# Causal cross-attention layer with layer norm and a routed expert feed-forward

A Trainium2 kernel in raw Bass, and a series of changes to it. Each change is traced through the code, then its result is given.

The kernel runs in phases that pass most intermediates through DRAM scratch tensors. `project` normalises the input and forms queries, keys and values in chunks of 512 tokens, splitting operands into high and low parts so that products keep precision. `attend` loops over 16 pairs of batch and head group: the tensor engine issues score chunks for row maxima, scores, values and sums, the scalar engine takes exponentials, gpsimd masks diagonal tiles and divides, and the vector engine reduces maxima and inverts denominators. `dispatch` and `expand` apply the output projection, the controller and the experts. Each engine runs its own queue, and within a phase the cross-engine order comes from counted semaphores.

## The inputs

The reference program's inputs, by name, type and shape:

~~~text
x: float32 [4, 1024, 512]
ctx_1024: float32 [4, 1024, 512]
L0_xattn_Wq: float32 [512, 512]
L0_xattn_Wk: float32 [512, 512]
L0_xattn_Wv: float32 [512, 512]
L0_xattn_bv: float32 [512]
L0_xattn_Wo: float32 [512, 512]
L0_xattn_bo: float32 [512]
L0_ffn_controller: float32 [512, 32, 4]
L0_ffn_f1: float32 [512, 32, 4, 32]
L0_ffn_bias: float32 [32, 4, 32]
L0_ffn_f2: float32 [32, 4, 32, 512]
~~~

## The kernel

This version passes the check below. Parts that the changes do not touch are left out, as marked.

~~~python
from contextlib import ExitStack
import concourse.bass as bass
from concourse import mybir
F32 = mybir.dt.float32
F32R = mybir.dt.float32r
BF16 = mybir.dt.bfloat16
ALU = mybir.AluOpType
ACT = mybir.ActivationFunctionType
AX = mybir.AxisListType
P = 128
B, S, D = 4, 1024, 512
H, HD = 16, 32
HG = 4
NG = H // HG
T = B * S
CH = 512
NCH = T // CH
KD = D // P
TT = CH // P
E, ES = 32, 4
NE = E * ES
F = 32
GT = E
NGR = T // GT
E4 = NE // 4
EPS = 1e-5
SCALE = float(HD) ** -0.5
MASKED = -1e30
class Plan:
    pass
def scratch(nc):
    m = Plan()
    m.q_hi = nc.dram_tensor("q_hi", (NG, P, T), F32).ap()
    m.q_lo = nc.dram_tensor("q_lo", (NG, P, T), F32).ap()
    m.k_hi = nc.dram_tensor("k_hi", (NG, P, T), F32).ap()
    m.k_lo = nc.dram_tensor("k_lo", (NG, P, T), F32).ap()
    m.v = nc.dram_tensor("v_rows", (T, D), F32).ap()
    m.o = nc.dram_tensor("o_t", (NG, P, T), F32).ap()
    m.pick = nc.dram_tensor("pick_rows", (T // P, NE, P), F32).ap()
    m.x2 = nc.dram_tensor("x_mid", (T, D), F32).ap()
    return m
def held(eng, value):
    return value if isinstance(value, int) else eng.snap(value)
def project(nc, a, m):
    with ExitStack() as ctx:
        def sb(name, shape, dt):
            return ctx.enter_context(nc.sbuf_tensor(name, shape, dt))
        def sem(name):
            return ctx.enter_context(nc.semaphore(name))
# ... lines 50 to 70 left out
        r0 = sb("r0", [P, TT], F32)
        r1 = sb("r1", [P, TT], F32)
        r2 = sb("r2", [P, TT], F32)
        rstd = sb("rstd", [P, TT], F32)
        gate = sb("gate", [P, 1], F32)
        bank = ctx.enter_context(nc.psum_tensor("p1_bank", [P, 8, 512], F32))
        w_in = sem("w_in")
        w_split = sem("w_split")
        x_loaded = sem("x_loaded")
        c_loaded = sem("c_loaded")
        c_hi_done = sem("c_hi_done")
        c_lo_done = sem("c_lo_done")
        chain = sem("chain")
        sd_ready = sem("sd_ready")
# ... lines 85 to 96 left out
        GPC = 16
        APC = 12
        CHAIN = 8
        with nc.Block() as block:
            @block.sync
            def _(sp):
                for i, w in enumerate((a.wq_t, a.wk_t, a.wv_t)):
                    sp.dma_start(w_raw[:, i], w.rearrange("(k p) n -> p k n", p=P)).then_inc(w_in, 16)
                sp.dma_start(ident[:], a.ident).then_inc(w_in, 16)
                sp.dma_start(bv_row[:], a.bv.unsqueeze(0).broadcast_to([P, D])).then_inc(w_in, 16)
                sp.dma_start(x_in[:], xr[0]).then_inc(x_loaded, 16)
                sp.dma_start(c_in[:], cr[0]).then_inc(c_loaded, 16)
                def body(c, last):
                    cur, nxt = held(sp, c), held(sp, c + 1)
                    x_free, k_done = held(sp, c * TT + TT), held(sp, c * GPC + 8)
                    v_done, q_done = held(sp, c * GPC + 12), held(sp, c * GPC + 16)
                    if not last:
                        sp.wait_ge(xn_ready, x_free)
                        sp.dma_start(x_in[:], xr[nxt]).then_inc(x_loaded, 16)
                        sp.wait_ge(c_lo_done, nxt)
                        sp.dma_start(c_in[:], cr[nxt]).then_inc(c_loaded, 16)
                    sp.wait_ge(lo_done, k_done)
                    sp.dma_start(by_chunk["k_hi"][cur], k_hi[:].bitcast(F32)).then_inc(k_stored, 16)
                    sp.dma_start(by_chunk["k_lo"][cur], k_lo[:].bitcast(F32)).then_inc(k_stored, 16)
                    sp.wait_ge(lo_done, v_done)
                    sp.dma_start(vr[cur], v_out[:]).then_inc(v_stored, 16)
                    sp.wait_ge(lo_done, q_done)
                    sp.dma_start(by_chunk["q_hi"][cur], q_hi[:].bitcast(F32)).then_inc(q_stored, 16)
                    sp.dma_start(by_chunk["q_lo"][cur], q_lo[:].bitcast(F32)).then_inc(q_stored, 16)
                with sp.Fori(0, NCH - 1) as c:
                    body(c, False)
                body(NCH - 1, True)
                sp.wait_ge(k_stored, 32 * NCH)
                sp.wait_ge(v_stored, 16 * NCH)
                sp.wait_ge(q_stored, 32 * NCH)
            @block.scalar
            def _(act):
                act.wait_ge(w_in, 80)
                for i in range(3):
                    act.copy(w_hi[:, i], w_raw[:, i]).then_inc(w_split, 1)
                def next_chunk_sd(c):
                    act.wait_ge(chain, c * CHAIN + 3)
                    act.activation(sd[:], ve[:], ACT.Sqrt).then_inc(sd_ready, 1)
                def next_chunk_hi(c, first):
                    act.wait_ge(c_loaded, 16 * c + 16)
                    if not first:
                        act.wait_ge(filled, (c - 1) * GPC + 12)
                    act.copy(c_hi[:], c_in[:]).then_inc(c_hi_done, 1)
                next_chunk_sd(0)
                next_chunk_hi(0, True)
                def body(c, first, last):
                    for k in range(KD):
                        act.wait_ge(filled, c * GPC + k + 1)
                        act.copy(t_hi[:, k], bank[:, k]).then_inc(hi_done, 1)
                    for g in range(NG):
                        act.wait_ge(filled, c * GPC + 4 + g + 1)
                        if not first and g == 0:
                            act.wait_ge(k_stored, 32 * c)
                        act.copy(k_hi[:, g], bank[:, 4 + g]).then_inc(hi_done, 1)
                    if not last:
                        next_chunk_sd(c + 1)
                        next_chunk_hi(c + 1, False)
                    for g in range(NG):
                        act.wait_ge(filled, c * GPC + 12 + g + 1)
                        if not first and g == 0:
                            act.wait_ge(q_stored, 32 * c)
                        act.copy(q_hi[:, g], bank[:, 4 + g]).then_inc(hi_done, 1)
                body(0, True, False)
                with act.Fori(1, NCH - 1) as c:
                    body(c, False, False)
                body(NCH - 1, False, True)
            @block.vector
            def _(dve):
# ... lines 170 to 179 left out
                def ln_apply(c, t, first):
                    if not first and t == 0:
                        dve.wait_ge(filled, (c - 1) * GPC + 4)
                    dve.tensor_scalar(xn[:, t], x_in[:, t], mv[:, t, 0:1], rstd[:, t:t + 1],
                                      ALU.subtract, ALU.mult).then_inc(xn_ready, 1)
                def ctx_lo(c, first):
                    dve.wait_ge(c_hi_done, c + 1)
                    dve.tensor_tensor(c_lo[:], c_in[:], c_hi[:].bitcast(F32), ALU.subtract).then_inc(c_lo_done, 1)
                def stats_all(c):
                    dve.wait_ge(x_loaded, 16 * c + 16)
# ... lines 190 to 196 left out
                    link(c, 3, dve.tensor_scalar(ve[:], mv[:, :, 1], EPS, None, ALU.add))
                stats_all(0)
                ln_rstd(0, 4)
                for t in range(TT):
                    ln_apply(0, t, True)
                ctx_lo(0, True)
                dve.wait_ge(w_split, 3)
                for i in range(3):
                    dve.tensor_tensor(w_lo[:, i], w_raw[:, i], w_hi[:, i].bitcast(F32), ALU.subtract).then_inc(w_split, 1)
                def body(c, first, last):
                    for k in range(KD):
                        dve.wait_ge(hi_done, c * APC + k + 1)
                        dve.tensor_tensor(t_lo[:, k], bank[:, k], t_hi[:, k].bitcast(F32),
                                          ALU.subtract).then_inc(lo_done, 1)
                    for g in range(NG):
                        dve.wait_ge(hi_done, c * APC + 4 + g + 1)
                        dve.tensor_tensor(k_lo[:, g], bank[:, 4 + g], k_hi[:, g].bitcast(F32),
                                          ALU.subtract).then_inc(lo_done, 1)
                    if not last:
                        stats_all(c + 1)
                    for t in range(TT):
                        dve.wait_ge(filled, c * GPC + 8 + t + 1)
                        if not first and t == 0:
                            dve.wait_ge(v_stored, 16 * c)
                        dve.tensor_tensor(v_out[:, t], bank[:, t], bv_row[:], ALU.add).then_inc(lo_done, 1)
                        if not last and t == 0:
                            ln_rstd(c + 1, 4)
                        if not last:
                            ln_apply(c + 1, t, False)
                    if not last:
                        ctx_lo(c + 1, False)
                    for g in range(NG):
                        dve.wait_ge(hi_done, c * APC + 8 + g + 1)
                        dve.tensor_tensor(q_lo[:, g], bank[:, 4 + g], q_hi[:, g].bitcast(F32),
                                          ALU.subtract).then_inc(lo_done, 1)
                body(0, True, False)
                with dve.Fori(1, NCH - 1) as c:
                    body(c, False, False)
                body(NCH - 1, False, True)
            @block.tensor
            def _(pe):
                pe.wait_ge(w_in, 80)
                pe.wait_ge(w_split, 6)
                def split_product(out, lhs, rhs):
                    for k in range(KD):
                        (lh, ll), (rh, rl) = lhs(k), rhs(k)
                        pe.matmul(out, lh, rh, start=(k == 0), stop=False)
                        pe.matmul(out, lh, rl, start=False, stop=False)
                        mm = pe.matmul(out, ll, rh, start=False, stop=(k == KD - 1))
                    mm.then_inc(filled, 1)
                def body(c, first):
                    pe.wait_ge(xn_ready, c * TT + TT)
                    for k in range(KD):
                        if not first:
                            pe.wait_ge(lo_done, (c - 1) * GPC + 8 + k + 1)
                        for t in range(TT):
                            mm = pe.transpose(bank[:, k, t * P:(t + 1) * P], xn[:, t, k * P:(k + 1) * P], ident[:])
                        mm.then_inc(filled, 1)
                    pe.wait_ge(c_lo_done, c + 1)
                    for g in range(NG):
                        if not first:
                            pe.wait_ge(lo_done, (c - 1) * GPC + 12 + g + 1)
                        split_product(bank[:, 4 + g],
                                      lambda k: [w[:, 1, k, g * P:(g + 1) * P] for w in (w_hi, w_lo)],
                                      lambda k: [c_hi[:, k], c_lo[:, k]])
                    for t in range(TT):
                        pe.wait_ge(lo_done, c * GPC + t + 1)
                        split_product(bank[:, t],
                                      lambda k: [x[:, k, t * P:(t + 1) * P] for x in (c_hi, c_lo)],
                                      lambda k: [w_hi[:, 2, k], w_lo[:, 2, k]])
                    for g in range(NG):
                        pe.wait_ge(lo_done, c * GPC + 4 + g + 1)
                        split_product(bank[:, 4 + g],
                                      lambda k: [w[:, 0, k, g * P:(g + 1) * P] for w in (w_hi, w_lo)],
                                      lambda k: [t_hi[:, k], t_lo[:, k]])
                body(0, True)
                with pe.Fori(1, NCH) as c:
                    body(c, False)
def attend(nc, a, m):
    NIT = B * NG
    ST = S // P
    SLOTS = 3
    R = 3 * HD
    STEPS = [(0, 0), (0, 3), (0, 1), (0, 2)] + [(1, j) for j in (4, 0, 5, 1, 6, 2, 7, 3)]
    NS = len(STEPS)
    WIDTH = [CH * (sh + 1) - max(CH * sh, P * j) for sh, j in STEPS]
    DIAG = [k for k, (sh, j) in enumerate(STEPS) if P * j >= CH * sh]
    CHUNKS = []
# ... lines 285 to 290 left out
    NC = len(CHUNKS)
    MAX_STEPS = 9
    LOADS = 7 * 16
    DUE = [NC * sum(WIDTH[:k]) // sum(WIDTH[:MAX_STEPS]) for k in range(MAX_STEPS + 1)]
    RP = 8
    RW = CH // RP
    AFTER = {6 + 3 * q: q for q in range(RP)}
    with ExitStack() as ctx:
        def sb(name, shape, dt):
            return ctx.enter_context(nc.sbuf_tensor(name, shape, dt))
        def sem(name):
            return ctx.enter_context(nc.semaphore(name))
# ... lines 303 to 305 left out
        pt = sb("p_t", [P, 2, HG, CH], F32)
        mask_f = sb("mask_f", [P, 2, P], F32)
        mask_st = sb("mask_st", [P, 2, P], BF16)
        ident = sb("ident2", [P, P], F32)
        ident_b = sb("ident_b", [P, P], BF16)
        ones = sb("ones", [P, HD], F32)
        mx_a = sb("mx_a", [P, HG * ST], F32)
        mx_b = sb("mx_b", [P, HG * ST], F32)
        mx = sb("mx", [P, HG * ST], F32)
        m_row = sb("m_row", [HG * ST, P], F32R)
        o_sb = sb("o_sb", [P, 2, CH], F32)
        d_sb = sb("d_sb", [P, 2, CH], F32)
        r_sb = sb("r_sb", [P, 2, CH], F32)
        o_n = sb("o_n", [P, 2, CH], F32)
        bank = ctx.enter_context(nc.psum_tensor("p2_bank", [P, 8, 512], F32))
        MX, OB, DB = 4, 6, 7
        const_in = sem("const_in")
        const_ready = sem("const_ready")
        loaded = [sem(f"loaded{i}") for i in range(SLOTS)]
        scored = sem("scored")
        exp_done = sem("exp_done")
        masked = sem("masked")
        step_done = sem("step_done")
        mx_filled = sem("mx_filled")
        mx_read = sem("mx_read")
# ... lines 331 to 338 left out
        def load(eng, it, slot):
            b, g = it // NG, it % NG
            for stack, parts in ((ks[slot], (m.k_hi, m.k_lo, m.k_hi)), (qs[slot], (m.q_hi, m.q_hi, m.q_lo))):
                for r, part in enumerate(parts):
                    src = part.rearrange("g (h p) (b s) -> b g p h s", p=HD, b=B)[b, g]
                    eng.dma_start(stack[r * HD:(r + 1) * HD].bitcast(F32), src).then_inc(loaded[slot], 16)
            src = m.v.rearrange("(b t p) (g n) -> b g p t n", b=B, p=P, g=NG)[b, g]
            eng.dma_start(vt[slot][:], src).then_inc(loaded[slot], 16)
        with nc.Block() as block:
            @block.sync
            def _(sp):
                sp.dma_start(mask_f[:], a.mask_st.rearrange("v s t -> s v t")).then_inc(const_in, 16)
                sp.dma_start(ident[:], a.ident).then_inc(const_in, 16)
                load(sp, 0, 0)
                load(sp, 1, 1)
# ... lines 354 to 357 left out
                def store(it, half, n):
                    sp.wait_ge(divided, n)
                    sp.dma_start(m.o.rearrange("g p (b s) -> b g p s", b=B)[it // NG, it % NG][:, half * CH:(half + 1) * CH],
                                 o_n[:, half]).then_inc(o_stored[half], 16)
                def body(it, slot, first, last, more):
                    prev = held(sp, it - 1)
                    ahead = held(sp, it + 2)
                    steps, two_it = held(sp, it * NS), held(sp, it * 2)
                    this_half, place_at = held(sp, it * 2 - 1), held(sp, it + 2)
                    if more:
                        if not first:
                            sp.wait_ge(step_done, steps)
                        load(sp, ahead, (slot + 2) % SLOTS)
                    if not first:
                        store(prev, 0, this_half)
                        store(prev, 1, two_it)
                    if not last:
                        place_max(place_at, (slot + 1) % SLOTS)
# ... lines 376 to 385 left out
                    sp.wait_ge(o_stored[half], 16 * NIT)
            @block.gpsimd
            def _(pool):
                pool.wait_ge(const_in, 32)
                pool.tensor_copy(ident_b[:], ident[:]).then_inc(const_ready, 1)
                pool.tensor_copy(mask_st[:], mask_f[:]).then_inc(const_ready, 1)
                def mask(it, k):
                    first_tile = STEPS[k][1] == 0
                    e0 = ident[:, 0:1]
                    for h in range(HG):
                        pool.wait_ge(exp_done, (it * NS + k) * HG + h + 1)
                        pool.tensor_tensor(pt[:, k % 2, h, 0:1], e0, e0, ALU.mult if first_tile else ALU.subtract)
                        part = pt[:, k % 2, h, 1:P]
                        pool.affine_select(part, part, [[1, P - 1]], ALU.is_ge, 0.0, base=0,
                                           channel_multiplier=-1).then_inc(masked, 1)
                def divide(it, half, first):
                    pool.wait_ge(inverted, (it * 2 + half) * RP + RP)
                    if not first:
                        pool.wait_ge(o_stored[half], it * 16)
                    pool.tensor_tensor(o_n[:, half], o_sb[:, half], r_sb[:, half], ALU.mult).then_inc(divided, 1)
                def body(it, first, second):
                    for k in DIAG:
                        mask(it, k)
                        if k == 0 and not first:
                            divide(it - 1, 0, second)
                        if k == 8 and not first:
                            divide(it - 1, 1, second)
                body(0, True, False)
                body(1, False, True)
                with pool.Fori(2, NIT) as it:
                    body(it, False, False)
                divide(NIT - 1, 0, False)
                divide(NIT - 1, 1, False)
            @block.vector
            def _(dve):
                dve.memset(ones[:], 1.0).then_inc(const_ready, 1)
                dve.memset(mx_b[:], -3e38).then_inc(const_ready, 1)
                for i in range(SLOTS):
                    dve.memset(ks[i][R:R + 1].bitcast(F32), 1.0).then_inc(const_ready, 1)
                dve.wait_ge(const_ready, 7)
                def invert(hf, half, q, first):
                    if q == 0:
                        dve.wait_ge(o_read, hf * 2 + 2)
                        if not first:
                            dve.wait_ge(divided, hf - 1)
                    dve.reciprocal(r_sb[:, half, q * RW:(q + 1) * RW], d_sb[:, half, q * RW:(q + 1) * RW]
                                   ).then_inc(inverted, 1)
                def maxima(it, first, older, older_first):
                    for n, (h, i, t0, w, diag) in enumerate(CHUNKS):
                        if n == 0 and not first:
                            dve.wait_ge(mx_ready, it)
                        dve.wait_ge(mx_filled, it * NC + n + 1)
                        to = mx_a if t0 == 0 else mx_b
                        dve.tensor_reduce(to[:, h * ST + i:h * ST + i + 1], bank[:, MX + n % 2, 0:w], AX.X,
                                          ALU.max).then_inc(mx_read, 1)
                        if n in AFTER and older:
                            invert(it * 2 - 3, 1, AFTER[n], older_first)
                    dve.wait_ge(mx_read, it * NC + NC)
                    if not first:
                        dve.wait_ge(mx_turned, it)
# ... lines 446 to 458 left out
            def _(act):
                def negate(it, first):
                    act.wait_ge(mx_turned, it + 1)
                    if not first:
                        act.wait_ge(m_placed, it * 16)
                    act.activation(m_row[:], bank[0:HG * ST, MX, 0:P], ACT.Copy, scale=-1.0).then_inc(m_row_ready, 1)
                def take(it, half, first):
                    act.wait_ge(step_done, it * NS + (4 if half == 0 else NS))
                    if not first:
                        act.wait_ge(divided, it * 2 + half - 1)
                    act.copy(o_sb[:, half], bank[:, OB]).then_inc(o_read, 1)
                    act.copy(d_sb[:, half], bank[:, DB]).then_inc(o_read, 1)
                def body(it, first, last):
                    for k, (sh, j) in enumerate(STEPS):
                        w = CH * (sh + 1) - max(CH * sh, P * j)
                        for h in range(HG):
                            act.wait_ge(scored, (it * NS + k) * HG + h + 1)
                            if h == 0 and not (first and k < 2):
                                act.wait_ge(step_done, it * NS + k - 1)
                            act.activation(pt[:, k % 2, h, 0:w], bank[:, h, 0:w], ACT.Exp,
                                           scale=SCALE).then_inc(exp_done, 1)
                        if k == 0 and not first:
                            take(it - 1, 1, False) if not isinstance(it, int) or it > 1 else take(0, 1, True)
                        if k == 4:
                            take(it, 0, first)
                        if k == MAX_STEPS and not last:
                            negate(it + 1, False)
                negate(0, True)
                body(0, True, False)
                body(1, False, False)
                with act.Fori(2, NIT - 1) as it:
                    body(it, False, False)
                body(NIT - 1, False, True)
                take(NIT - 1, 1, False)
            @block.tensor
            def _(pe):
                pe.wait_ge(const_ready, 7)
                def chunk(it, n, slot, first):
                    h, i, t0, w, diag = CHUNKS[n]
                    if n == 0 and not first:
                        pe.wait_ge(m_row_ready, it)
                    if not (first and n < 2):
                        pe.wait_ge(mx_read, it * NC + n - 1)
                    out = bank[:, MX + n % 2, 0:w]
                    mm = pe.matmul(out, qs[slot][0:R, h, i * P:(i + 1) * P], ks[slot][0:R, h, t0:t0 + w],
                                   start=True, stop=not diag)
                    if diag:
                        mm = pe.matmul(bank[:, MX + n % 2, w - P:w], ident_b[:], mask_st[:, 1 if i == 0 else 0],
                                       start=False, stop=True)
                    mm.then_inc(mx_filled, 1)
                def turn(it):
                    pe.wait_ge(mx_ready, it + 1)
                    pe.transpose(bank[0:HG * ST, MX, 0:P], mx[:], ident[:]).then_inc(mx_turned, 1)
                def scores(it, k, slot, first, heads):
                    sh, j = STEPS[k]
                    s0 = max(CH * sh, P * j)
                    w = CH * (sh + 1) - s0
                    if k == 0 and heads[0] == 0:
                        pe.wait_ge(m_placed, it * 16 + 16)
                    for h in heads:
                        if not (first and k == 0):
                            pe.wait_ge(exp_done, (it * NS + k - 1) * HG + h + 1)
                        pe.matmul(bank[:, h, 0:w], ks[slot][0:R + 1, h, j * P:(j + 1) * P],
                                  qs[slot][0:R + 1, h, s0:s0 + w], start=True, stop=True).then_inc(scored, 1)
                def values(it, k, slot, first):
                    sh, j = STEPS[k]
                    s0 = max(CH * sh, P * j)
                    w = CH * (sh + 1) - s0
                    c0 = s0 - CH * sh
                    if k in (0, 4) and not (first and k == 0):
                        pe.wait_ge(o_read, (it * 2 + sh) * 2)
                    for h in range(HG):
                        if k in DIAG:
                            pe.wait_ge(masked, (it * len(DIAG) + DIAG.index(k)) * HG + h + 1)
                        else:
                            pe.wait_ge(exp_done, (it * NS + k) * HG + h + 1)
                        pe.matmul(bank[h * HD:(h + 1) * HD, OB, c0:c0 + w], vt[slot][:, j, h * HD:(h + 1) * HD],
                                  pt[:, k % 2, h, 0:w], start=(k in (0, 4)), stop=(k in (3, NS - 1)),
                                  tile_position=(0, h * HD), skip_group_check=True)
                def sums(k):
                    sh, j = STEPS[k]
                    c0 = max(0, P * j - CH * sh)
                    w = CH - c0
                    for h in range(HG):
                        mm = pe.matmul(bank[h * HD:(h + 1) * HD, DB, c0:c0 + w], ones[:],
                                       pt[:, k % 2, h, 0:w], start=(k in (0, 4)), stop=(k in (3, NS - 1)),
                                       tile_position=(0, h * HD), skip_group_check=True)
                    mm.then_inc(step_done, 1)
                def body(it, slot, first, last, load_count):
                    nslot = (slot + 1) % SLOTS
                    for k in range(NS):
                        due = []
                        if not last:
                            if k == 0:
                                pe.wait_ge(loaded[nslot], load_count)
                            if k < MAX_STEPS:
                                due = list(range(DUE[k], DUE[k + 1]))
                        def some(parts_left):
                            for _ in range(-(-len(due) // parts_left)):
                                chunk(it + 1, due.pop(0), nslot, False)
                        nxt = (it, k + 1, slot) if k < NS - 1 else None if last else (it + 1, 0, nslot)
                        if nxt:
                            scores(*nxt, False, (0, 1))
                        some(4)
                        if nxt:
                            scores(*nxt, False, (2, 3))
                        if k == MAX_STEPS and not last:
                            turn(it + 1)
                        some(3)
                        values(it, k, slot, first)
                        some(2)
                        sums(k)
                        some(1)
                pe.wait_ge(loaded[0], LOADS)
                for n in range(NC):
                    chunk(0, n, 0, True)
                turn(0)
                scores(0, 0, 0, True, range(HG))
                body(0, 0, True, False, LOADS)
                with pe.Fori(0, (NIT - 4) // SLOTS) as g:
                    for u in range(SLOTS):
                        body(g * SLOTS + (1 + u), (1 + u) % SLOTS, False, False,
                             (g + (2 + u) // SLOTS + 1) * LOADS)
                for it in range(NIT - 3, NIT):
                    body(it, it % SLOTS, False, it == NIT - 1, ((it + 1) // SLOTS + 1) * LOADS)
def dispatch(nc, a, m, inner):
    NT = S // P
    GB = S // GT
    GQ = P // GT
    CHAIN = 7
    with ExitStack() as ctx:
        def sb(name, shape, dt):
            return ctx.enter_context(nc.sbuf_tensor(name, shape, dt))
        def sem(name):
            return ctx.enter_context(nc.semaphore(name))
# ... lines 594 to 625 left out
        bank = ctx.enter_context(nc.psum_tensor("p3_bank", [P, 8, 512], F32))
        A, TB, LB, DB, EB, FB = 0, 2, 3, 4, 5, (7, 4)
# ... lines 628 to 661 left out
        with nc.Block() as block:
            @block.sync
            def _(sp):
                for dst, src in ((wo_raw, a.wo_t.rearrange("(k p) n -> p k n", p=P)),
                                 (ident[:], a.ident), (ctl[:], a.controller.rearrange("(k p) n -> p k n", p=P)),
                                 (bo_row[:], a.bo.unsqueeze(0).broadcast_to([P, D])),
                                 (tie[:], a.tie_row.unsqueeze(0).broadcast_to([P, GT])),
                                 (blocks[:], a.block_cols), (bias[:], a.bias_col)):
                    sp.dma_start(dst, src).then_inc(const_in, 16)
                def load(i, n, first):
                    tile, free = held(sp, i), held(sp, i - 1)
                    if not (first and n < 2):
                        sp.wait_ge(o_lo_done, free)
                    sp.dma_start(o_raw[:, n % 2], o_src[tile]).then_inc(o_loaded[n % 2], 16)
                    if not (first and n < 2):
                        sp.wait_ge(x2_done, free)
                    sp.dma_start(xb[:, n % 2], x_src[tile]).then_inc(x_loaded[n % 2], 16)
                load(0, 0, True)
                load(1, 1, True)
                sp.dma_start(f1[:], a.f1.rearrange("(k p) n -> p k n", p=P)).then_inc(f1_in, 16)
                for n in range(2, NT):
                    load(n, n, True)
                with sp.Fori(1, B) as b:
                    for n in range(NT):
                        load(b * NT + n, n, False)
# ... lines 687 to 690 left out
            @block.gpsimd
            def _(pool):
                pool.wait_ge(const_in, 16 * 7)
                def o_part(b, n):
                    pool.wait_ge(o_hi_done, b * NT + n + 1)
                    pool.tensor_tensor(o_lo[:, n % 2], o_raw[:, n % 2], o_hi[:, n % 2].bitcast(F32),
                                       ALU.subtract).then_inc(o_lo_done, 1)
                def x_part(b, n):
                    pool.wait_ge(x_loaded[n % 2], (b * (NT // 2) + n // 2) * 16 + 16)
                    pool.tensor_tensor(xb[:, n % 2], xb[:, n % 2], bo_row[:], ALU.add).then_inc(xb_done, 1)
                def body(b, first, last):
                    for n in range(NT):
                        i = b * NT + n
                        if n < NT - 1 or not last:
                            o_part(b + (n + 1) // NT, (n + 1) % NT)
                            x_part(b + (n + 1) // NT, (n + 1) % NT)
                        pool.wait_ge(xn_hi_done, i + 1)
                        if not (first and n < 2):
                            pool.wait_ge(gathered, (i - 1) * KD)
                        pool.tensor_tensor(xn_lo[:, n % 2], xn[:], xn_hi[:, n % 2].bitcast(F32),
                                           ALU.subtract).then_inc(xn_lo_done, 1)
                o_part(0, 0)
                x_part(0, 0)
                body(0, True, False)
                with pool.Fori(1, B - 1) as b:
                    body(b, False, False)
                body(B - 1, False, True)
# ... lines 718 to 945 left out
def expand(nc, a, m, inner):
    GB = S // GT
    NT = S // P
    GQ = P // GT
    RING = 4
    STAGE = 8
    AHEAD = 3
    COMBINE = 5
    NDMA = 16
    with ExitStack() as ctx:
        def sb(name, shape, dt):
            return ctx.enter_context(nc.sbuf_tensor(name, shape, dt))
        def sem(name):
            return ctx.enter_context(nc.semaphore(name))
# ... lines 960 to 970 left out
        bank = ctx.enter_context(nc.psum_tensor("p4_bank", [P, 8, 512], F32))
# ... lines 972 to 993 left out
        JL = E4 // NDMA
        with nc.Block() as block:
# ... lines 996 to 1029 left out
            def _(pool):
                pool.wait_ge(c_in, 16)
                def prepare(b, j, first):
                    if j % 2 == 0:
                        if j == 0:
                            pool.wait_ge(in_lo_done, b + 1)
                        if not (first and j < 4):
                            pool.wait_ge(made, b * E4 + j - 2)
                        src = values[:, b, j:j + 2].unsqueeze(2).broadcast_to([P, 2, 4, GB])
                        pool.tensor_tensor(d_lo[:, j // 2 % 2], src,
                                           blocks[:].unsqueeze(1).unsqueeze(3).broadcast_to([P, 2, 4, GB]),
                                           ALU.mult).then_inc(d_lo_done, 1)
                    else:
                        pool.wait_ge(w_hi_done, b * E4 + j + 1)
                        pool.tensor_tensor(w_lo[:, j % RING], f2[:, j], w_hi[:, j % RING].bitcast(F32),
                                           ALU.subtract).then_inc(w_lo_p, 1)
                for j in range(E4):
                    prepare(0, j, True)
                with pool.Fori(1, B) as b:
                    for j in range(E4):
                        prepare(b, j, False)
            @block.scalar
            def _(act):
                def prepare(b, j, first):
                    if j == 0:
                        if not first:
                            act.wait_ge(d_hi_done, b * (E4 // 2))
                            act.wait_ge(in_lo_done, b)
                        act.copy(in_hi[:], values[:, b]).then_inc(in_hi_done, 1)
                    if first and j % JL == 0:
                        act.wait_ge(f2_in[j // JL], 16)
                    if not (first and j < RING):
                        act.wait_ge(made, b * E4 + j - RING + 1)
                        if j % 2 == 0:
                            act.wait_ge(w_lo_v, b * (E4 // 2) + j // 2 - 1)
                        else:
                            act.wait_ge(w_lo_p, b * (E4 // 2) + j // 2 - 1)
                    act.copy(w_hi[:, j % RING], f2[:, j]).then_inc(w_hi_done, 1)
                def body(b, first, last):
                    for j in range(E4):
                        nj = j + AHEAD
                        if nj < E4:
                            prepare(b, nj, first)
                        elif not last:
                            prepare(b + 1, nj - E4, False)
                        if j % 2 == 0:
                            act.wait_ge(made, b * E4 + j + 1)
                            if not (first and j < STAGE):
                                act.wait_ge(moved[j % STAGE], (b * (E4 // STAGE) + j // STAGE) * 16)
                            act.copy(stage[:, j % STAGE], bank[:, j % RING]).then_inc(staged_a, 1)
                for j in range(AHEAD):
                    prepare(0, j, True)
                body(0, True, False)
                with act.Fori(1, B - 1) as b:
                    body(b, False, False)
                body(B - 1, False, True)
            @block.vector
            def _(dve):
                dve.wait_ge(c_in, 16)
                def prepare(b, j, first):
                    if j % 2 == 0:
                        if j == 0:
                            dve.wait_ge(in_hi_done, b + 1)
                            dve.tensor_tensor(values[:, b], values[:, b], in_hi[:].bitcast(F32),
                                              ALU.subtract).then_inc(in_lo_done, 1)
                        if not (first and j < 4):
                            dve.wait_ge(made, b * E4 + j - 2)
                        src = in_hi[:, j:j + 2].bitcast(F32).unsqueeze(2).broadcast_to([P, 2, 4, GB])
                        dve.tensor_tensor(d_hi[:, j // 2 % 2], src,
                                          blocks[:].unsqueeze(1).unsqueeze(3).broadcast_to([P, 2, 4, GB]),
                                          ALU.mult).then_inc(d_hi_done, 1)
                        dve.wait_ge(w_hi_done, b * E4 + j + 1)
                        dve.tensor_tensor(w_lo[:, j % RING], f2[:, j], w_hi[:, j % RING].bitcast(F32),
                                          ALU.subtract).then_inc(w_lo_v, 1)
                def add(b):
                    dve.wait_ge(x_in, b * NT * 16)
                    for n in range(NT):
                        dve.wait_ge(summed, (b - 1) * NT + n + 1)
                        dve.tensor_tensor(x2[:, n], bank[:, RING + n % RING], x2[:, n], ALU.add).then_inc(added, 1)
                def body(b, first, last):
                    for j in range(E4):
                        nj = j + AHEAD
                        if nj < E4:
                            prepare(b, nj, first)
                        elif not last:
                            prepare(b + 1, nj - E4, False)
                        if j % 2 == 1:
                            dve.wait_ge(made, b * E4 + j + 1)
                            if not (first and j < STAGE):
                                dve.wait_ge(moved[j % STAGE], (b * (E4 // STAGE) + j // STAGE) * 16)
                            dve.tensor_copy(stage[:, j % STAGE], bank[:, j % RING]).then_inc(staged_v, 1)
                        if j == COMBINE and not first:
                            add(b)
                for j in range(AHEAD):
                    prepare(0, j, True)
                body(0, True, False)
                with dve.Fori(1, B - 1) as b:
                    body(b, False, False)
                body(B - 1, False, True)
                add(B)
            @block.tensor
            def _(pe):
                def make(b, j, first):
# ... lines 1133 to 1143 left out
                    pe.matmul(to, dh, w_lo[:, r], start=False, stop=False)
                    pe.matmul(to, dl, w_hi[:, r], start=False, stop=True).then_inc(made, 1)
                def combine(b, oldest):
                    pe.wait_ge(pick_in, b * 16)
                    for u in range(STAGE):
                        pe.wait_ge(moved[u], b * (E4 // STAGE) * 16)
                    for n in range(NT):
                        if not (oldest and n < RING):
                            pe.wait_ge(added, (b - 1) * NT + n - RING + 1)
                        for g in range(GQ):
                            mm = pe.matmul(bank[g * GT:(g + 1) * GT, RING + n % RING],
                                           pick[:, n, g * GT:(g + 1) * GT], y[:, n * GQ + g],
                                           start=True, stop=True, tile_position=(0, g * GT))
                        mm.then_inc(summed, 1)
                def body(b, first):
                    for j in range(E4):
                        make(b, j, first)
                        if j == COMBINE and not first:
                            combine(b, isinstance(b, int) and b == 1)
# ... lines 1163 to 1167 left out
def build(nc, a, m, phases=(1, 2, 3, 4)):
# ... lines 1169 to 1172 left out
    with nc.sbuf_tensor("inner", [P, E4, NGR], F32) as inner:
# ... lines 1174 to 1176 left out
def layout(**inputs):
    import numpy as np
    def arr(x):
        return np.ascontiguousarray(np.asarray(x))
# ... lines 1181 to 1186 left out
    out = {
# ... lines 1188 to 1194 left out
        "bo": arr(i["L0_xattn_bo"]),
        "controller": arr(i["L0_ffn_controller"]).reshape(D, NE),
        "f1": arr(i["L0_ffn_f1"]).reshape(D, NE * F),
        "bias_col": arr(arr(i["L0_ffn_bias"]).reshape(4, E4, F).transpose(0, 2, 1)).reshape(P, E4),
        "f2": arr(arr(i["L0_ffn_f2"]).reshape(4, E4, F, D).transpose(0, 2, 1, 3)).reshape(P, E4, D),
        "ident": np.eye(P, dtype=np.float32),
        "mask_st": arr(np.stack([ban.T, ban0.T])),
        "tie_row": np.linspace(0.0, 1e-6, GT, dtype=np.float32),
        "block_cols": arr((r[:, None] // 32 == np.arange(4)[None, :]).astype(np.float32)),
    }
    return out
def kernel(**inputs):
    import numpy as np
# ... lines 1208 to 1211 left out
    for name, x in layout(**inputs).items():
        arrays["in_" + name] = x
        a.__dict__[name] = nc.dram_tensor("in_" + name, x.shape, mybir.dt.from_np(x.dtype), kind="ExternalInput").ap()
    a.out = nc.dram_tensor("out", (B, S, D), F32, kind="ExternalOutput").ap()
# ... lines 1216 to 1219 left out
~~~

## The check

Each version is built for the chip and then run in the instruction-level simulator with its race detector on. The run must end, and the outputs must be finite and agree with the reference within bounds. A version can fail by a data race (a PSUM bank conflict among them), a semaphore race, a deadlock, NaN or inf, wrong values, a read of memory that it has not written, or a refusal by the build. The simulator fills memory that was never written with NaN and refuses most reads of bytes that still belong to an earlier tile.

## Change 1, to the kernel above

~~~diff
--- before.py
+++ after.py
@@ -74,8 +74,11 @@
         rstd = sb("rstd", [P, TT], F32)
         gate = sb("gate", [P, 1], F32)
         bank = ctx.enter_context(nc.psum_tensor("p1_bank", [P, 8, 512], F32))
-        w_in = sem("w_in")
-        w_split = sem("w_split")
+        W_ORDER = (1, 2, 0)
+        consts_in = sem("consts_in")
+        w_in = [sem(f"w_in{i}") for i in range(3)]
+        w_hi_done = sem("w_hi_done")
+        w_lo_done = sem("w_lo_done")
         x_loaded = sem("x_loaded")
         c_loaded = sem("c_loaded")
         c_hi_done = sem("c_hi_done")
@@ -100,12 +103,13 @@
         with nc.Block() as block:
             @block.sync
             def _(sp):
-                for i, w in enumerate((a.wq_t, a.wk_t, a.wv_t)):
-                    sp.dma_start(w_raw[:, i], w.rearrange("(k p) n -> p k n", p=P)).then_inc(w_in, 16)
-                sp.dma_start(ident[:], a.ident).then_inc(w_in, 16)
-                sp.dma_start(bv_row[:], a.bv.unsqueeze(0).broadcast_to([P, D])).then_inc(w_in, 16)
                 sp.dma_start(x_in[:], xr[0]).then_inc(x_loaded, 16)
+                sp.dma_start(ident[:], a.ident).then_inc(consts_in, 16)
+                sp.dma_start(bv_row[:], a.bv.unsqueeze(0).broadcast_to([P, D])).then_inc(consts_in, 16)
                 sp.dma_start(c_in[:], cr[0]).then_inc(c_loaded, 16)
+                for i in W_ORDER:
+                    w = (a.wq_t, a.wk_t, a.wv_t)[i]
+                    sp.dma_start(w_raw[:, i], w.rearrange("(k p) n -> p k n", p=P)).then_inc(w_in[i], 16)
                 def body(c, last):
                     cur, nxt = held(sp, c), held(sp, c + 1)
                     x_free, k_done = held(sp, c * TT + TT), held(sp, c * GPC + 8)
@@ -131,9 +135,10 @@
                 sp.wait_ge(q_stored, 32 * NCH)
             @block.scalar
             def _(act):
-                act.wait_ge(w_in, 80)
-                for i in range(3):
-                    act.copy(w_hi[:, i], w_raw[:, i]).then_inc(w_split, 1)
+                def weight_hi(n):
+                    i = W_ORDER[n]
+                    act.wait_ge(w_in[i], 16)
+                    act.copy(w_hi[:, i], w_raw[:, i]).then_inc(w_hi_done, 1)
                 def next_chunk_sd(c):
                     act.wait_ge(chain, c * CHAIN + 3)
                     act.activation(sd[:], ve[:], ACT.Sqrt).then_inc(sd_ready, 1)
@@ -144,10 +149,14 @@
                     act.copy(c_hi[:], c_in[:]).then_inc(c_hi_done, 1)
                 next_chunk_sd(0)
                 next_chunk_hi(0, True)
+                weight_hi(0)
                 def body(c, first, last):
                     for k in range(KD):
                         act.wait_ge(filled, c * GPC + k + 1)
                         act.copy(t_hi[:, k], bank[:, k]).then_inc(hi_done, 1)
+                    if first:
+                        weight_hi(1)
+                        weight_hi(2)
                     for g in range(NG):
                         act.wait_ge(filled, c * GPC + 4 + g + 1)
                         if not first and g == 0:
@@ -200,14 +209,21 @@
                 for t in range(TT):
                     ln_apply(0, t, True)
                 ctx_lo(0, True)
-                dve.wait_ge(w_split, 3)
-                for i in range(3):
-                    dve.tensor_tensor(w_lo[:, i], w_raw[:, i], w_hi[:, i].bitcast(F32), ALU.subtract).then_inc(w_split, 1)
+                def weight_lo(n):
+                    i = W_ORDER[n]
+                    dve.wait_ge(w_hi_done, n + 1)
+                    dve.tensor_tensor(w_lo[:, i], w_raw[:, i], w_hi[:, i].bitcast(F32),
+                                      ALU.subtract).then_inc(w_lo_done, 1)
+                weight_lo(0)
                 def body(c, first, last):
                     for k in range(KD):
                         dve.wait_ge(hi_done, c * APC + k + 1)
                         dve.tensor_tensor(t_lo[:, k], bank[:, k], t_hi[:, k].bitcast(F32),
                                           ALU.subtract).then_inc(lo_done, 1)
+                    if first:
+                        dve.wait_ge(consts_in, 32)
+                        weight_lo(1)
+                        weight_lo(2)
                     for g in range(NG):
                         dve.wait_ge(hi_done, c * APC + 4 + g + 1)
                         dve.tensor_tensor(k_lo[:, g], bank[:, 4 + g], k_hi[:, g].bitcast(F32),
@@ -235,8 +251,7 @@
                 body(NCH - 1, False, True)
             @block.tensor
             def _(pe):
-                pe.wait_ge(w_in, 80)
-                pe.wait_ge(w_split, 6)
+                pe.wait_ge(consts_in, 32)
                 def split_product(out, lhs, rhs):
                     for k in range(KD):
                         (lh, ll), (rh, rl) = lhs(k), rhs(k)
@@ -253,17 +268,23 @@
                             mm = pe.transpose(bank[:, k, t * P:(t + 1) * P], xn[:, t, k * P:(k + 1) * P], ident[:])
                         mm.then_inc(filled, 1)
                     pe.wait_ge(c_lo_done, c + 1)
+                    if first:
+                        pe.wait_ge(w_lo_done, 1)
                     for g in range(NG):
                         if not first:
                             pe.wait_ge(lo_done, (c - 1) * GPC + 12 + g + 1)
                         split_product(bank[:, 4 + g],
                                       lambda k: [w[:, 1, k, g * P:(g + 1) * P] for w in (w_hi, w_lo)],
                                       lambda k: [c_hi[:, k], c_lo[:, k]])
+                    if first:
+                        pe.wait_ge(w_lo_done, 2)
                     for t in range(TT):
                         pe.wait_ge(lo_done, c * GPC + t + 1)
                         split_product(bank[:, t],
                                       lambda k: [x[:, k, t * P:(t + 1) * P] for x in (c_hi, c_lo)],
                                       lambda k: [w_hi[:, 2, k], w_lo[:, 2, k]])
+                    if first:
+                        pe.wait_ge(w_lo_done, 3)
                     for g in range(NG):
                         pe.wait_ge(lo_done, c * GPC + 4 + g + 1)
                         split_product(bank[:, 4 + g],
~~~

The weight loads of `project` get per-matrix semaphores, the splits are counted on `w_hi_done` and `w_lo_done`, both run in `W_ORDER`, and the splits are interleaved with the first chunk's work. Two things are to be checked: whether each `w_lo_done` count on the tensor engine covers the `w_hi` and `w_lo` slices its next products read, and whether `weight_hi` and `weight_lo` sit in their queues so that no engine waits in a cycle.

`weight_hi(0)` waits `w_in[1]` for 16 and raises `w_hi_done` to 1; `weight_lo(0)` waits for that 1 and raises `w_lo_done` to 1. The scalar and vector queues are FIFO, so counts 2 and 3 stand for matrices 2 and 0. The tensor engine waits 1 before products of `w[:, 1, k, ...]`, 2 before `w_hi[:, 2, k], w_lo[:, 2, k]`, and 3 before `w[:, 0, k, ...]`. Each count covers both slices. Each matrix has its own load semaphore, so 16 means the whole matrix. `ident` and `bv_row` share `consts_in`, awaited at 32 before either is read.

The sync engine issues its seven first loads without a wait. The first split precedes `body(0)` on both queues, and the transposes that raise `filled` to 4 need no weights. The other splits stand after `t_hi` and `t_lo` and before `k_hi` and `k_lo`: they need only those transposes and the loads. The key products need `w_lo_done` 1, already behind. When the tensor engine waits for 2 and 3, the splits owe it nothing further, so no circle closes.

Verdict: it passes the check.

Result: the version passed the check.

## Change 2, on top of change 1

~~~diff
--- before.py
+++ after.py
@@ -342,6 +342,7 @@
         MX, OB, DB = 4, 6, 7
         const_in = sem("const_in")
         const_ready = sem("const_ready")
+        row_ready = sem("row_ready")
         loaded = [sem(f"loaded{i}") for i in range(SLOTS)]
         scored = sem("scored")
         exp_done = sem("exp_done")
@@ -410,6 +411,9 @@
                 pool.wait_ge(const_in, 32)
                 pool.tensor_copy(ident_b[:], ident[:]).then_inc(const_ready, 1)
                 pool.tensor_copy(mask_st[:], mask_f[:]).then_inc(const_ready, 1)
+                pool.wait_ge(const_ready, 4)
+                for i in range(SLOTS):
+                    pool.memset(ks[i][R:R + 1].bitcast(F32), 1.0).then_inc(row_ready, 1)
                 def mask(it, k):
                     first_tile = STEPS[k][1] == 0
                     e0 = ident[:, 0:1]
@@ -441,9 +445,7 @@
             def _(dve):
                 dve.memset(ones[:], 1.0).then_inc(const_ready, 1)
                 dve.memset(mx_b[:], -3e38).then_inc(const_ready, 1)
-                for i in range(SLOTS):
-                    dve.memset(ks[i][R:R + 1].bitcast(F32), 1.0).then_inc(const_ready, 1)
-                dve.wait_ge(const_ready, 7)
+                dve.wait_ge(const_ready, 4)
                 def invert(hf, half, q, first):
                     if q == 0:
                         dve.wait_ge(o_read, hf * 2 + 2)
@@ -513,7 +515,7 @@
                 take(NIT - 1, 1, False)
             @block.tensor
             def _(pe):
-                pe.wait_ge(const_ready, 7)
+                pe.wait_ge(const_ready, 4)
                 def chunk(it, n, slot, first):
                     h, i, t0, w, diag = CHUNKS[n]
                     if n == 0 and not first:
@@ -594,6 +596,7 @@
                 for n in range(NC):
                     chunk(0, n, 0, True)
                 turn(0)
+                pe.wait_ge(row_ready, SLOTS)
                 scores(0, 0, 0, True, range(HG))
                 body(0, 0, True, False, LOADS)
                 with pe.Fori(0, (NIT - 4) // SLOTS) as g:
~~~

The memsets of row `R` of the `ks` buffers move from the vector engine to gpsimd, signalled by a new `row_ready`, and the `const_ready` waits drop to 4. Two things are to be checked: whether every matmul that reads row `R` of any `ks` slot follows `row_ready` reaching `SLOTS`, and whether `const_ready` at 4 covers every constant its waiters read.

`R` is 96. `load` fills rows `r * HD` to `(r + 1) * HD` for three parts, rows 0 to 95, so row 96 is written only by the three memsets, each raising `row_ready` by 1. `chunk` reads `ks[slot][0:R, ...]`; only `scores` reads `0:R + 1`. Its first call stands behind `pe.wait_ge(row_ready, SLOTS)`, and all others come later on that queue. A count of 3 needs every memset, so each slot's row is ready. The first `mask` waits `exp_done`, which follows `scored` and so that same 3.

`const_ready` has four increments left: the copies into `ident_b` and `mask_st`, and the vector memsets of `ones` and `mx_b`. A wait for 4 therefore means all four constants. `ident` has landed too, since the copies follow `pool.wait_ge(const_in, 32)`. The two vector memsets head their queue without a wait, so gpsimd's wait for 4 ends. It also holds the row memsets until gpsimd's own copies complete, an order that successive Pool instructions do not give across cores.

Verdict: it passes the check.

Result: the version passed the check.

## Change 3, to the kernel above

This one passes the check and is taken as given; later changes start from it.

~~~diff
--- before.py
+++ after.py
@@ -309,6 +309,7 @@
         ident = sb("ident2", [P, P], F32)
         ident_b = sb("ident_b", [P, P], BF16)
         ones = sb("ones", [P, HD], F32)
+        gate = sb("gate2", [1, 1], F32)
         mx_a = sb("mx_a", [P, HG * ST], F32)
         mx_b = sb("mx_b", [P, HG * ST], F32)
         mx = sb("mx", [P, HG * ST], F32)
~~~

## Change 4, on top of change 3

~~~diff
--- before.py
+++ after.py
@@ -391,13 +391,17 @@
                 pool.tensor_copy(ident_b[:], ident[:]).then_inc(const_ready, 1)
                 pool.tensor_copy(mask_st[:], mask_f[:]).then_inc(const_ready, 1)
                 def mask(it, k):
-                    first_tile = STEPS[k][1] == 0
-                    e0 = ident[:, 0:1]
+                    j = STEPS[k][1]
                     for h in range(HG):
                         pool.wait_ge(exp_done, (it * NS + k) * HG + h + 1)
-                        pool.tensor_tensor(pt[:, k % 2, h, 0:1], e0, e0, ALU.mult if first_tile else ALU.subtract)
-                        part = pt[:, k % 2, h, 1:P]
-                        pool.affine_select(part, part, [[1, P - 1]], ALU.is_ge, 0.0, base=0,
+                        pool.memset(gate[:], 0.0)
+                        c = 1 if j == 0 else 0
+                        if j == 0:
+                            keep_0 = pt[:, k % 2, h, 0:1]
+                            pool.affine_select(keep_0, keep_0, [[0, 1]], ALU.is_ge, 0.0, base=0,
+                                               channel_multiplier=-1)
+                        part = pt[:, k % 2, h, c:P]
+                        pool.affine_select(part, part, [[1, P - c]], ALU.is_ge, 0.0, base=c - 1,
                                            channel_multiplier=-1).then_inc(masked, 1)
                 def divide(it, half, first):
                     pool.wait_ge(inverted, (it * 2 + half) * RP + RP)
~~~

In `mask`, the `tensor_tensor` that wrote column 0 is replaced by `affine_select` calls whose range depends on `j`, with a memset of `gate` for each head. Two things are to be checked: whether column 0 of `pt` in every diagonal tile gets values that leave the normalised output correct, and whether `masked` is raised only once all writes to that tile of `pt` are finished.

For `j == 0` the first `affine_select` covers column 0 with pattern `[[0, 1]]` and `base=0`: 0 - p >= 0 keeps partition 0 alone. Query 0 then has one weight, which cancels in the division. For other `j`, `c` is 0 and `base` is -1, so column 0 gives -1 - p and is zeroed. The column is right. `masked` hangs on the head's last `affine_select`; each Q7 core works in order and completion joins all eight, so the column-0 write is finished as well.

The memset of `gate` is the third place. It has no `then_inc`. In `mask(0, 0)`, head 0 issues it behind `exp_done` 1 and head 1 again behind `exp_done` 2. Those counts come from exponentials that wait only for `scored`, which does not depend on the first memset. The second write thus has no wait on the first, and the Trainium skill's "GPSIMD Engine Reference" says completion does not hold back the next Pool instruction. A chip would not be harmed: core 0 serves partition 0 both times and writes 0.0. The race detector still counts two unsynchronised writes to `gate`.

Verdict: it fails with a data race.

Result: the version failed with a data race.

~~~text
RaceCondition: Single-core race (core 0)
WRITE(gate2) without proper synchronization with prior op WRITE(gate2) which is Pool instruction #7, but this WRITE is only synchronized with Pool instructions through #6.
Prior Instruction I-1199 :  PL Memset wait:S[exp_done]>=1 out=[dt.float32@gate2_set:[[1, 1], [1, 1]]] mode=Const constant=0 
Current Instruction I-1203 :  PL Memset wait:S[exp_done]>=2 out=[dt.float32@gate2_set:[[1, 1], [1, 1]]] mode=Const constant=0 
~~~
